# A change to a kernel

A Trainium2 kernel in raw Bass. Each change is traced through the code before it is run; then its result is given, and at the end why.

## The inputs

From the reference program:

~~~python
kernel_name = 'mk_seq_preln_d2_jaxref_r4_5c98be'
~~~

The reference program's inputs, by name, type and shape:

~~~text
L0_attn_x: float32 [8, 1024, 256]
L0_attn_Wq: float32 [256, 256]
L0_attn_Wk: float32 [256, 256]
L0_attn_Wv: float32 [256, 256]
L0_ffn_w_gate: float32 [704, 256]
L0_ffn_w_up: float32 [704, 256]
L0_ffn_w_down: float32 [256, 704]
L1_attn_Wq: float32 [256, 256]
L1_attn_bq: float32 [256]
L1_attn_Wk: float32 [256, 256]
L1_attn_bk: float32 [256]
L1_attn_Wv: float32 [256, 256]
L1_attn_bv: float32 [256]
L1_attn_Wo: float32 [256, 256]
L1_attn_bo: float32 [256]
L1_attn_proj: float32 [64, 16]
L1_attn_W1: float32 [1024, 256]
L1_attn_b1: float32 [1024]
L1_attn_W2: float32 [256, 1024]
L1_attn_b2: float32 [256]
L1_attn_g2: float32 [256]
L1_attn_be2: float32 [256]
L1_attn_g3: float32 [256]
L1_attn_be3: float32 [256]
L1_ffn_ln_gamma: float32 [256]
L1_ffn_ln_beta: float32 [256]
L1_ffn_fc1_q: int32 [256, 1024]
L1_ffn_fc1_scales: float32 [2, 1024]
L1_ffn_fc1_bias: float32 [1024]
L1_ffn_fc2_q: int32 [1024, 256]
L1_ffn_fc2_scales: float32 [8, 256]
L1_ffn_fc2_bias: float32 [256]
~~~

## The kernel

This version passes the check below. Parts that the changes do not touch are left out, as marked.

~~~python
import math
from contextlib import ExitStack
import numpy as np
import concourse.bass as bass
from concourse import mybir
F32 = mybir.dt.float32
F32R = mybir.dt.float32r
I32 = mybir.dt.int32
ALU = mybir.AluOpType
ACT = mybir.ActivationFunctionType
AX = mybir.AxisListType
P = 128
B, S, D = 8, 1024, 256
# ... lines 14 to 17 left out
BANK = 512
# ... lines 19 to 68 left out
        before = self.sem_scope, self.sems
# ... lines 70 to 102 left out
    def __init__(self, core, name, n, slots=1):
        self.core, self.blocks = core, n // BLK
# ... lines 105 to 130 left out
class Fp4Weights:
# ... lines 132 to 134 left out
        self.core, self.raw = core, raw
# ... lines 136 to 155 left out
    def vector(self, dve, tally, b, stage):
# ... lines 157 to 163 left out
        elif stage == 2:
# ... lines 165 to 191 left out
def make_constants(core, pool, made):
# ... lines 193 to 196 left out
    pool.affine_select(out=ident[:, :], in_=ident[:, :], compare_op=ALU.not_equal, fill=1.0,
# ... lines 198 to 202 left out
def attention_layer(core, dram, fp4_weights):
    nc = core.nc
    with ExitStack() as ctx:
        outer, core.ctx = core.ctx, ctx
# ... lines 207 to 228 left out
        ps_score = psum("a_ps_score", [P, 4 * BANK])
        ps_turn = [psum(f"a_ps_turn{s}", [P, BANK]) for s in range(2)]
        ps_out = [psum(f"a_ps_out{s}", [P, BANK]) for s in range(2)]
        core.ctx = outer
# ... lines 233 to 255 left out
        FILLS = [("q", 0), ("q", 1), ("v", 0), ("v", 1), ("q", 2), ("q", 3), ("v", 2), ("v", 3)]
# ... lines 257 to 265 left out
        def probs_at(i):
            return slice(BANK * (i // 2 % 2) if banks[i] == 1 else 0, None)
        def xn_fill(m):
            return m % 2, slice((m // 2) * BANK, (m // 2 + 1) * BANK)
        def proj_fill(m):
            bank = ps_score[:, (m % 4) * BANK:(m % 4 + 1) * BANK]
            what, n = FILLS[m]
            if what == "q":
                c, half = n % 2, n // 2
                return bank, part(qT, slice(None), c, slice(half * BANK, (half + 1) * BANK))
            return bank, tuple(e[:, 2 * n:2 * n + 2, :].rearrange("p t d -> p (t d)") for e in v)
        def probs_cols(i, k):
            return slice(k * BANK, min((i + 1) * P, (k + 1) * BANK))
# ... lines 279 to 286 left out
        def schedule(tile, front, skip_turn, order):
            def projections(b, begin, beside):
                for m in range(begin, len(FILLS)):
                    front(b, "p", m)
                    beside(m - 2)
                for i in range(2):
                    tile(b, "scores", i)
                    beside(len(FILLS) - 2 + i)
            def body(b, last):
# ... lines 296 to 306 left out
                for e in order.split():
# ... lines 308 to 311 left out
                    elif not last:
# ... lines 313 to 337 left out
        def _(pool):
# ... lines 339 to 341 left out
            pool.affine_select(out=mask[:, :], in_=mask[:, :], compare_op=ALU.is_ge, fill=MASKED,
# ... lines 343 to 368 left out
        def _(dve):
# ... lines 370 to 396 left out
            def tile(b, what, i):
                s = i % 2
                if what == "scores":
                    dve.wait_ge(score_done, b * TB + i + 1)
                    at = first_bank(i) * BANK
                    dve.tensor_reduce(neg_max[:, i:i + 1], ps_score[:, at:at + (i + 1) * P], AX.X, ALU.max, negate=True).then_inc(max_ready, 1)
                elif what == "turn":
# ... lines 404 to 409 left out
                elif what == "fp4":
                    fp4_weights.vector(dve, fp4_tally, b, i)
                elif what == "moments":
# ... lines 413 to 424 left out
                elif what == "weigh":
# ... lines 426 to 432 left out
            def front(b, what, m):
# ... lines 434 to 436 left out
                elif what == "w":
                    for c in range(KD):
                        dve.wait_ge(w_score_hi, c + 1)
                        dve.scalar_tensor_tensor(w_score[1][:, c, :], ps_score[:, c * BANK:c * BANK + D], D ** -0.5,
                                                 w_score[0][:, c, :].bitcast(F32), ALU.mult, ALU.subtract).then_inc(w_score_lo, 1)
                elif what == "t":
# ... lines 443 to 446 left out
                else:
                    bank, (hi, lo) = proj_fill(m)
                    dve.wait_ge(proj_hi, b * len(FILLS) + m + 1)
# ... lines 450 to 454 left out
        def _(act):
            def tile(b, what, i):
                s = i % 2
                if what == "scores":
# ... lines 459 to 461 left out
                    at = first_bank(i) * BANK
                    act.activation(probs[:, s, probs_at(i)][:, 0:(i + 1) * P], ps_score[:, at:at + (i + 1) * P],
                                   ACT.Exp, bias=neg_max[:, i:i + 1], accum_out=row_sum[:, i:i + 1]).then_inc(probs_ready, 1)
                elif what == "turn":
# ... lines 466 to 470 left out
                elif what == "fp4" and i == 1:
                    fp4_weights.scalar(act, b)
            def front(b, what, m):
# ... lines 474 to 478 left out
                elif what == "w":
                    for c in range(KD):
                        act.wait_ge(w_score_done, c + 1)
                        act.activation(w_score[0][:, c, :], ps_score[:, c * BANK:c * BANK + D], ACT.Copy,
                                       scale=D ** -0.5).then_inc(w_score_hi, 1)
                elif what == "t":
# ... lines 485 to 487 left out
                elif what == "p":
                    bank, (hi, lo) = proj_fill(m)
                    act.wait_ge(proj_done, b * len(FILLS) + m + 1)
# ... lines 491 to 493 left out
        def _(pe):
            def tile(b, what, i):
                s = i % 2
                if what == "scores":
                    at = first_bank(i) * BANK
                    if i < 4:
                        pe.wait_ge(proj_lo, b * len(FILLS) + 5 + i)
# ... lines 501 to 512 left out
                elif what == "turn":
# ... lines 514 to 520 left out
                elif what == "weigh":
# ... lines 522 to 527 left out
            def front(b, what, m):
                first = isinstance(b, int)
                if what == "w":
                    pe.wait_ge(weights_split, 8)
                    for c in range(KD):
                        for k in range(KD):
                            mm = product(pe, ps_score[:, c * BANK:c * BANK + D],
# ... lines 535 to 537 left out
                elif what == "t":
# ... lines 539 to 545 left out
                elif what == "p":
# ... lines 547 to 550 left out
                    if m >= 4:
                        pe.wait_ge(proj_lo, b * len(FILLS) + m - 3)
                    elif not first:
                        pe.wait_ge(probs_ready, b * TB - 1 + m // 2)
                    bank = proj_fill(m)[0]
                    what, n = FILLS[m]
                    if what == "q":
                        c, half = n % 2, n // 2
                        for k in range(KD):
                            mm = product(pe, bank, part(w_score, slice(None), k, slice(c * P, (c + 1) * P)),
                                         part(xnT, slice(None), k, slice(half * BANK, (half + 1) * BANK)),
# ... lines 562 to 570 left out
        core.ctx = outer
def wait_count(eng, sem, value):
    if not (isinstance(value, int) and value <= 0):
        eng.wait_ge(sem, value)
class Pipeline:
    def __init__(self, eng, turns, groups, unroll=2, between={}, fill={}):
        self.eng, self.turns, self.groups, self.unroll, self.between = eng, turns, groups, unroll, between
        self.fill = fill
        self.phases = [phase for group in groups for phase in group]
        self.depth = max(lag for lag, _ in self.phases)
    def group(self, g, s):
        for lag, run in self.groups[g]:
            if 0 <= s - lag < self.turns:
                run(s - lag, (s - lag) % self.unroll)
    def step(self, s):
        if s in self.fill:
            for lag, run in self.fill[s]:
                run(s - lag, (s - lag) % self.unroll)
        else:
            for g in range(len(self.groups)):
                self.group(g, s)
        if s in self.between:
            self.between[s]()
    def run(self, begin=0, end=None):
        turns, unroll = self.turns, self.unroll
        first = -(-max(self.depth + 2, begin) // unroll) * unroll
        last = turns - (turns - first) % unroll
        for s in range(begin, first):
            self.step(s)
        with self.eng.Fori(0, (last - first) // unroll) as i:
            for k in range(unroll):
                for lag, run in self.phases:
                    run(i * unroll + (first + k - lag), (k - lag) % unroll)
        for s in range(last, turns + self.depth if end is None else end):
            self.step(s)
def cross(ending, beginning, turn, hooks={}):
    for s in range(turn, turn + CROSSED):
        for g in range(len(ending.groups)):
            ending.group(g, s)
            beginning.group(g, s - turn)
            if (s, g) in hooks:
                hooks[s, g]()
    beginning.run(begin=CROSSED)
def all_but_last(turns, run):
    def phase(t, s):
        if not (isinstance(t, int) and t == turns - 1):
            run(t, s)
    return phase
def pipeline(eng, turns, phases, unroll=2, between={}, fill={}):
    Pipeline(eng, turns, [phases], unroll, between, fill).run()
def fp4_layer(core, dram, weights, performer_raw, ready):
    nc = core.nc
    with ExitStack() as ctx:
        outer, core.ctx = core.ctx, ctx
        sbuf, psum, sem = core.sbuf, core.psum, core.sem
        x, ident = core.x, core.ident
        def pair(name, shape):
            return tuple(sbuf(f"f_{name}_{e}", shape, F32R) for e in ("hi", "lo"))
        gate_w, up_w = pair("gate_w", [P, KD, FF]), pair("up_w", [P, KD, FF])
        down_w = pair("down_w", [P, KF, D])
        fills = []
        full = KF - KF % 4
        for raw_w, w in ((weights.gate, gate_w), (weights.up, up_w)):
            for c in range(KD):
                for r0, r1 in ((0, full), (full, KF)):
                    moves = [(raw_w[0:min(P, FF - r * P), r, c * P:(c + 1) * P], (r - r0) * P) for r in range(r0, r1)]
                    c0, c1 = r0 * P, min(FF, r1 * P)
                    fills.append((moves, P, c1 - c0, part(w, slice(None), c, slice(c0, c1))))
        for r in range(KF - 1):
            moves = [(weights.down[:, c, r * P:(r + 1) * P], c * P) for c in range(D // P)]
            fills.append((moves, P, D, part(down_w, slice(None), r)))
        moves = [(weights.down[:, c, FF - P:FF], c * P) for c in range(D // P)]
        fills.append((moves, P, D, part(down_w, slice(None), KF - 1)))
        core.ctx = ctx
        N = T // G
        SLOTS = 3
        n_q = [sbuf(f"f_n_q{s}", [P, G * D]) for s in range(SLOTS)]
        h_q = [sbuf(f"f_h_q{s}", [P, G * FF]) for s in range(SLOTS)]
        n_fp4 = Fp4(core, "f_n", G * D, SLOTS)
        h_fp4 = Fp4(core, "f_h", G * FF, SLOTS)
        n_T = [pair(f"n_T{s}", [P, G * KD * P]) for s in range(SLOTS)]
        h_T = [pair(f"h_T{j}", [P, KF * P]) for j in range(G)]
        silu = sbuf("f_silu", [P, G, FF])
        ps_gate = psum("f_ps_gate", [P, 2, BANK])
        ps_up = psum("f_ps_up", [P, 2, BANK])
        ps_n = psum("f_ps_n", [P, G * KD * P])
        ps_h = psum("f_ps_h", [P, 2 * BANK])
        ps_down = psum("f_ps_down", [P, G * D])
        ps_w = [ps_gate[:, a, :] for a in range(2)] + [ps_up[:, a, :] for a in range(2)]
        ps_w_down = [ps_h[:, a * D:(a + 1) * D] for a in range(4)] + [ps_down[:, a * D:(a + 1) * D] for a in range(2)]
        WIDE_FILLS, FILLS = 4 * KD, 4 * KD + KF
        last_moments, last_var_eps = Moments(core, "f_last", TB), sbuf("f_last_var_eps", [P, TB])
        last, first = slice((B - 1) * TB, B * TB), slice(0, TB)
        first_moments, first_var_eps = Moments(core, "f_first", TB), sbuf("f_first_var_eps", [P, TB])
        def bank_of(n):
            return ps_w[n % 4] if n < WIDE_FILLS else ps_w_down[n - WIDE_FILLS]
        core.ctx = outer
        w_turned, w_hi, w_lo = sem("f_w_turned"), sem("f_w_hi"), sem("f_w_lo")
        last_step, last_var_ready, last_rstd_ready = sem("f_last_step"), sem("f_last_var_ready"), sem("f_last_rstd_ready")
        n_step, h_step = sem("f_n_step"), sem("f_h_step")
        n_round_step, h_round_step = sem("f_n_round_step"), sem("f_h_round_step")
        n_made, n_stepped = sem("f_n_made"), sem("f_n_stepped")
        h_stepped = sem("f_h_stepped")
        n_scaled, n_divided, n_rounded, n_quantised = (sem(f"f_n_{e}") for e in ("scaled", "divided", "rounded", "quantised"))
        h_scaled, h_divided, h_rounded, h_quantised = (sem(f"f_h_{e}") for e in ("scaled", "divided", "rounded", "quantised"))
        n_turned, n_hi, n_lo = sem("f_n_turned"), sem("f_n_hi"), sem("f_n_lo")
        h_turned, h_hi, h_lo = sem("f_h_turned"), sem("f_h_hi"), sem("f_h_lo")
        gate_done, up_done = sem("f_gate_done"), sem("f_up_done")
        silu_ready, h_ready = sem("f_silu_ready"), sem("f_h_ready")
        down_done, x_updated = sem("f_down_done"), sem("f_x_updated")
        ready.name_sems()
        first_step, first_var_ready, first_rstd_ready = sem("f_first_step"), sem("f_first_var_ready"), sem("f_first_rstd_ready")
        block = ctx.enter_context(nc.Block())
        @block.sync
        def _(sync):
            sync.wait_ge(w_turned, FILLS)
            performer_raw.load(sync, dram)
        @block.gpsimd
        def _(pool):
            core.clear_finished(pool)
            def clear_raw():
                pool.wait_ge(w_turned, FILLS)
                performer_raw.clear(pool)
            def last_roots():
                pool.wait_ge(last_var_ready, 1)
                pool.tensor_tensor(core.rstd[:, last], last_var_eps[:, :], core.minus_half[:, :], ALU.pow).then_inc(last_rstd_ready, 1)
                pool.wait_ge(last_rstd_ready, 1)
                pool.tensor_tensor(core.shift[:, last], core.mean[:, last], core.rstd[:, last], ALU.mult).then_inc(last_rstd_ready, 1)
            def first_roots():
                pool.wait_ge(first_var_ready, 1)
                pool.tensor_tensor(core.rstd[:, first], first_var_eps[:, :], core.minus_half[:, :], ALU.pow).then_inc(first_rstd_ready, 1)
                ready.constants(pool)
            def divide_n(t, s):
                pool.wait_ge(n_scaled, t + 1)
                n_fp4.divide(pool, n_q[s][:, :], s).then_inc(n_divided, 1)
            def restore_n(t, s):
                pool.wait_ge(n_rounded, t + 1)
                n_fp4.restore(pool, n_q[s][:, :], s).then_inc(n_quantised, 1)
            def divide_h(t, s):
                pool.wait_ge(h_scaled, t + 1)
                h_fp4.divide(pool, h_q[s][:, :], s).then_inc(h_divided, 1)
            def restore_h(t, s):
                pool.wait_ge(h_rounded, t + 1)
                h_fp4.restore(pool, h_q[s][:, :], s).then_inc(h_quantised, 1)
            pipeline(pool, N, [(6, divide_h), (6, restore_h), (3, restore_n), (2, divide_n)], SLOTS,
                     between={7: clear_raw, 8: last_roots, N + 5: first_roots})
            pool.wait_ge(first_rstd_ready, 1)
        @block.vector
        def _(dve):
            n_tally, h_tally = Tally(dve, n_step, 4), Tally(dve, h_step, 4)
            n_round, h_round = Tally(dve, n_round_step, 1), Tally(dve, h_round_step, 1)
            def scales_n(t, s):
                n_tally.turn(t)
                dve.wait_ge(n_made, t + 1)
                n_fp4.scales(dve, n_tally, n_q[s][:, :], s)
                n_tally.wait()
                n_tally.close()
                dve.sem_inc(n_scaled, 1)
            def round_n(t, s):
                n_round.turn(t)
                dve.wait_ge(n_stepped, t + 1)
                n_fp4.round(dve, n_round, n_q[s][:, :]).then_inc(n_rounded, 1)
                n_round.close()
            def multiply(j):
                def phase(t, s):
                    dve.wait_ge(silu_ready, G * t + j + 1)
                    dve.wait_ge(up_done, G * t + j + 1)
                    wait_count(dve, h_turned, G * (t - SLOTS + 1))
                    dve.tensor_tensor(h_q[s][:, j * FF:(j + 1) * FF].rearrange("p (a n) -> p a n", a=2), ps_up[:, :, 0:FH],
                                      silu[:, j, :].rearrange("p (a n) -> p a n", a=2), ALU.mult).then_inc(h_ready, 1)
                return phase
            def scales_h(t, s):
                h_tally.turn(t)
                dve.wait_ge(h_ready, G * t + G)
                h_fp4.scales(dve, h_tally, h_q[s][:, :], s)
                h_tally.wait()
                h_tally.close()
                dve.sem_inc(h_scaled, 1)
            def round_h(t, s):
                h_round.turn(t)
                dve.wait_ge(h_stepped, t + 1)
                h_fp4.round(dve, h_round, h_q[s][:, :]).then_inc(h_rounded, 1)
                h_round.close()
            def add_down(t, s):
                dve.wait_ge(down_done, G * (t + 1))
                xt = x[:, bass.ds(G * t, G), :]
                dve.tensor_tensor(xt, ps_down[:, :].rearrange("p (j d) -> p j d", j=G), xt,
                                  ALU.add).then_inc(x_updated, 1)
            def split_n(t, s):
                dve.wait_ge(n_hi, t + 1)
                dve.tensor_tensor(n_T[s][1][:, :], ps_n[:, :], n_T[s][0][:, :].bitcast(F32), ALU.subtract).then_inc(n_lo, 1)
            def split_h(j):
                def phase(t, s):
                    dve.wait_ge(h_hi, G * t + j + 1)
                    hi, lo = h_T[j]
                    dve.tensor_tensor(lo[:, :], ps_h[:, 0:KF * P], hi[:, :].bitcast(F32), ALU.subtract).then_inc(h_lo, 1)
                return phase
            def low_weights(*ns):
                def run():
                    for n in ns:
                        moves, rows, cols, w = fills[n]
                        dve.wait_ge(w_hi, n + 1 if n < WIDE_FILLS else FILLS)
                        dve.tensor_tensor(w[1], bank_of(n)[0:rows, 0:cols], w[0].bitcast(F32), ALU.subtract).then_inc(w_lo, 1)
                    if n == FILLS - 1:
                        dve.wait_ge(w_lo, FILLS)
                        dve.memset(down_w[1][0:FL, KF - 1, :].bitcast(F32), 0.0).then_inc(w_lo, 1)
                        dve.memset(down_w[0][0:FL, KF - 1, :].bitcast(F32), 0.0).then_inc(w_lo, 1)
                return run
            def last_statistics():
                step = Tally(dve, last_step, last_moments.steps)
                last_moments.take(dve, step, [x[:, j, :] for j in range((B - 1) * TB, B * TB)])
                last_moments.combine(dve, step, last_var_eps[:, :], EPS, mean=core.mean[:, last], sign=-1).then_inc(last_var_ready, 1)
                step.close()
            def first_statistics():
                step = Tally(dve, first_step, first_moments.steps)
                dve.wait_ge(x_updated, TB // G)
                first_moments.take(dve, step, [x[:, j, :] for j in range(TB)])
                first_moments.combine(dve, step, first_var_eps[:, :], EPS, mean=core.mean[:, first]).then_inc(first_var_ready, 1)
                step.close()
            pipeline(dve, N, [(8, add_down), (4, split_n), (7, split_h(0)), (3, round_n), (6, round_h), (5, multiply(0)),
# ... lines 791 to 800 stand in the diff
            dve.wait_ge(ready.proj_step, 3)
        @block.scalar
        def _(act):
            def high_n(t, s):
                act.wait_ge(n_turned, t + 1)
                wait_count(act, up_done, G * (t - SLOTS + 1))
                act.activation(n_T[s][0][:, :], ps_n[:, :], ACT.Copy).then_inc(n_hi, 1)
            def gate(j):
                def phase(t, s):
                    act.wait_ge(gate_done, G * t + j + 1)
                    wait_count(act, h_ready, G * (t - 1) + j + 1)
                    act.activation(silu[:, j, :].rearrange("p (a n) -> p a n", a=2), ps_gate[:, :, 0:FH],
                                   ACT.Silu).then_inc(silu_ready, 1)
                return phase
            def high_h(j):
                def phase(t, s):
                    act.wait_ge(h_turned, G * t + j + 1)
                    wait_count(act, down_done, G * (t - 1) + j + 1)
                    act.activation(h_T[j][0][:, :], ps_h[:, 0:KF * P], ACT.Copy).then_inc(h_hi, 1)
                return phase
            def steps_n(t, s):
                act.wait_ge(n_divided, t + 1)
                wait_count(act, n_rounded, t)
                n_fp4.steps(act, n_q[s][:, :]).then_inc(n_stepped, 1)
            def steps_h(t, s):
                act.wait_ge(h_divided, t + 1)
                wait_count(act, h_rounded, t)
                h_fp4.steps(act, h_q[s][:, :]).then_inc(h_stepped, 1)
            def normalise(t, s):
                wait_count(act, n_turned, t - SLOTS + 1)
                for j in range(G):
                    tile = bass.ds(G * t + j, 1)
                    mm = act.activation(n_q[s][:, j * D:(j + 1) * D], x[:, G * t + j, :], ACT.Identity,
                                        scale=core.rstd[:, tile], bias=core.shift[:, tile])
                mm.then_inc(n_made, 1)
            def high_weights(*ns):
                def run():
                    for n in ns:
                        moves, rows, cols, w = fills[n]
                        act.wait_ge(w_turned, n + 1 if n < WIDE_FILLS else FILLS)
                        act.activation(w[0], bank_of(n)[0:rows, 0:cols], ACT.Copy).then_inc(w_hi, 1)
                return run
            pipeline(act, N, [(4, high_n), (7, high_h(0)), (3, steps_n), (5, gate(0)), (6, steps_h), (7, high_h(1)),
                              (1, normalise), (5, gate(1))], SLOTS,
                     fill={6: [(4, high_n), (5, gate(0)), (3, steps_n), (6, steps_h), (1, normalise), (5, gate(1))]},
                     between={1: high_weights(0, 1, 2, 3), 3: high_weights(4, 5, 6, 7),
                              5: high_weights(*range(WIDE_FILLS, FILLS)), 9: lambda: act.wait_ge(last_rstd_ready, 2),
                              N + 5: lambda: ready.high(act)})
        @block.tensor
        def _(pe):
            def turn_n(t, s):
                pe.wait_ge(n_quantised, t + 1)
                wait_count(pe, n_lo, t)
                for j in range(G):
                    for c in range(KD):
                        k = j * KD + c
                        mm = pe.transpose(ps_n[:, k * P:(k + 1) * P],
                                          n_q[s][:, j * D + c * P:j * D + (c + 1) * P], ident[:, :])
                mm.then_inc(n_turned, 1)
            def widen(j, which):
# ... lines 861 to 867 stand in the diff
                        for c in range(KD):
                            k = j * KD + c
                            mm = product(pe, ps[:, a, 0:FH], part(n_T[s], slice(None), slice(k * P, (k + 1) * P)),
                                         part(w, slice(None), c, slice(a * FH, (a + 1) * FH)),
                                         start=(c == 0), stop=(c == KD - 1))
                    mm.then_inc(done, 1)
                return phase
            def turn_h(j):
                def phase(t, s):
                    if isinstance(t, int) and t == 0:
                        pe.wait_ge(w_lo, FILLS)
                    pe.wait_ge(h_quantised, t + 1)
                    wait_count(pe, h_lo, G * t + j)
                    for c in range(KF):
                        at = j * FF + min(c * P, FF - P)
                        mm = pe.transpose(ps_h[:, c * P:(c + 1) * P], h_q[s][:, at:at + P], ident[:, :])
                    mm.then_inc(h_turned, 1)
                return phase
            def narrow(j):
                def phase(t, s):
                    if j == 0:
                        if isinstance(t, int) and t == 0:
                            pe.wait_ge(w_lo, FILLS + 2)
                        wait_count(pe, x_updated, t)
                    pe.wait_ge(h_lo, G * t + j + 1)
                    out = ps_down[:, j * D:(j + 1) * D]
                    for c in range(KF):
                        mm = product(pe, out, part(h_T[j], slice(None), slice(c * P, (c + 1) * P)), part(down_w, slice(None), c),
                                     start=(c == 0), stop=(c == KF - 1))
                    mm.then_inc(down_done, 1)
                return phase
            def turn_weights(*ns):
                for n in ns:
                    moves, rows, cols, w = fills[n]
                    if n < WIDE_FILLS:
                        wait_count(pe, w_lo, n - 3)
                    for src, at in moves:
                        mm = pe.transpose(bank_of(n)[0:rows, at:at + src.shape[0]], src, ident[0:src.shape[0], 0:src.shape[0]])
                    mm.then_inc(w_turned, 1)
            def late(s):
                return [(5, widen(0, 0)), (5, widen(0, 1)), (4, turn_n)] + [(7, turn_h(0)), (7, turn_h(1))][:2 * (s == 7)]
            turn_weights(*range(WIDE_FILLS))
            pipeline(pe, N, [(4, turn_n), (7, turn_h(0)), (5, widen(0, 0)), (5, widen(0, 1)), (7, turn_h(1)),
                             (5, widen(1, 0)), (7, narrow(0)), (5, widen(1, 1)), (7, narrow(1))], SLOTS,
                     fill={5: late(5) + [(5, widen(1, 0)), (5, widen(1, 1))], 6: late(6) + [(5, widen(1, 0)), (5, widen(1, 1))],
                           7: late(7) + [(5, widen(1, 0)), (7, narrow(0)), (5, widen(1, 1)), (7, narrow(1))]},
                     between={4: lambda: turn_weights(*range(WIDE_FILLS, FILLS))})
        core.ctx = outer
    core.release_finished()
HEADS, DH, M = 16, 16, 64
KEPS = 1e-4
PAIRS = HEADS // 2
VW = DH + 1
HC = HEADS // KD
STORED = 16 * B * TB // 4 + 1
class PerformerRaw:
    FREE = 4 * KD * D
    ROWS = FREE + 2 * HEADS * M
    def __init__(self, raw):
        self.w = raw[:, 0:self.FREE].rearrange("p (n c d) -> p n c d", n=4, c=KD)
        self.proj = raw[:, self.FREE:self.FREE + HC * M]
        self.qf = [raw[:, self.FREE + s * HEADS * M:self.FREE + (s + 1) * HEADS * M] for s in range(2)]
        self.bv = raw[:, self.ROWS:self.ROWS + D]
        self.bias = {n: raw[:, self.ROWS + D + k * KD:self.ROWS + D + (k + 1) * KD] for k, n in enumerate("kq")}
    def name_sems(self, core):
        self.loaded, self.cleared = core.sem("p_loaded"), core.sem("p_cleared")
        self.LOADS = len("kvqo") + len("kq") + 1 + HC
    def clear(self, pool):
        pool.memset(self.proj[:, :], 0.0).then_inc(self.cleared, 1)
    def load(self, sync, dram):
        for k, n in enumerate("kvqo"):
            sync.dma_start(self.w[:, k], dram[f"p_w{n}T"].rearrange("(c p) o -> p c o", p=P)).then_inc(self.loaded, 16)
        for n in "kq":
            sync.dma_start(self.bias[n][:, :], dram[f"p_b{n}"]).then_inc(self.loaded, 16)
        sync.dma_start(self.bv[:, :], dram["p_bv"].partition_broadcast(P)).then_inc(self.loaded, 16)
        sync.wait_ge(self.cleared, 1)
        for h in range(HC):
            sync.dma_start(self.proj[h * DH:(h + 1) * DH, h * M:(h + 1) * M], dram["p_projT"]).then_inc(self.loaded, 16)
class PerformerReady:
    def __init__(self, core, raw, ctx):
        self.core, self.raw = core, raw
        self.first_half, self.second_half = (ctx.enter_context(ExitStack()) for _ in range(2))
        outer, core.ctx = core.ctx, self.first_half
        sbuf = core.sbuf
        def pair(name, shape):
            return tuple(sbuf(f"{name}_{e}", shape, F32R) for e in ("hi", "lo"))
        self.w = {n: pair(f"p_w{n}", [P, KD, D]) for n in "kvq"}
        self.attn = [self.kept(f"p_attn{s}", [P, 2, D]) for s in range(2)]
        self.wo = self.kept_pair("p_wo", [P, KD, D])
        self.proj = pair("p_proj", [P, HC * M])
        self.square_sum = sbuf("p_square_sum", [P, KD, HEADS])
        self.keps = sbuf("p_keps", [P, P])
        self.ones = sbuf("p_ones", [HEADS, P])
        self.weights = (self.w["k"], self.w["v"], self.w["q"], self.wo)
        core.ctx = outer
    def kept(self, name, shape, dtype=F32):
        return self.second_half.enter_context(self.core.nc.sbuf_tensor(name, shape, dtype, side="right"))
    def kept_pair(self, name, shape):
        return tuple(self.kept(f"{name}_{e}", shape, F32R) for e in ("hi", "lo"))
    def name_sems(self):
        self.raw.name_sems(self.core)
        self.made, self.w_hi, self.w_lo, self.proj_step = (self.core.sem(f"p_{e}") for e in ("made", "w_hi", "w_lo", "proj_step"))
    def constants(self, pool):
        keps, ones, square_sum, made = self.keps, self.ones, self.square_sum, self.made
        pool.memset(keps[:, :], KEPS).then_inc(made, 1)
        pool.memset(ones[:, :], 1.0).then_inc(made, 1)
        pool.memset(square_sum[:, :, :], 0.0).then_inc(made, 1)
        pool.wait_ge(made, 3)
        for c in range(KD):
            pool.memset(square_sum[:, c, c * HC:(c + 1) * HC], 0.5 * DH ** -0.5).then_inc(made, 1)
        pool.wait_ge(made, 3 + KD)
        for c in range(KD):
            part_c = square_sum[:, c, c * HC:(c + 1) * HC]
            pool.affine_select(out=part_c, in_=part_c, compare_op=ALU.is_ge, fill=0.0, base=0,
                               pattern=[[-DH, HC]], channel_multiplier=1).then_inc(made, 1)
            pool.wait_ge(made, 4 + KD + 2 * c)
            pool.affine_select(out=part_c, in_=part_c, compare_op=ALU.is_ge, fill=0.0, base=DH - 1,
                               pattern=[[DH, HC]], channel_multiplier=-1).then_inc(made, 1)
        pool.wait_ge(made, 3 + 3 * KD)
    def split_proj(self, dve):
        step, raw = Tally(dve, self.proj_step), self.raw
        dve.wait_ge(raw.loaded, 16 * raw.LOADS)
        step.add(dve.tensor_scalar(raw.proj[:, :], raw.proj[:, :], DH ** -0.25, None, ALU.mult))
        step.wait()
        split(dve, part(self.proj, slice(None)), raw.proj[:, :], step)
    def low(self, dve, *ks):
        for k in ks:
            to = self.weights[k]
            dve.wait_ge(self.w_hi, k + 1)
            dve.tensor_tensor(to[1][:, :, :], self.raw.w[:, k], to[0][:, :, :].bitcast(F32), ALU.subtract).then_inc(self.w_lo, 1)
# ... lines 998 to 1001 left out
def performer_layer(core, dram, attn_dram, out_dram, raw, mlp_raw, ready):
    nc = core.nc
    outer = core.ctx
    with ExitStack() as ctx:
        first_half, second_half, banks = ready.first_half, ready.second_half, ctx.enter_context(ExitStack())
        core.ctx = first_half
# ... lines 1008 to 1014 left out
        core.ctx = first_half
# ... lines 1016 to 1020 left out
        squares = sbuf("p_squares", [P, 2, KD, BANK])
# ... lines 1022 to 1037 left out
        core.ctx = banks
        ps_turn = psum("p_ps_turn", [P, 2 * BANK])
        ps_feat = [psum(f"p_ps_feat{s}", [P, 2 * BANK]) for s in range(2)]
        ps_a = psum("p_ps_a", [P, BANK])
        ps_b = psum("p_ps_b", [P, BANK])
# ... lines 1043 to 1045 left out
        core.ctx = ctx
        mlp_layer = PerformerMlp(core, dram, attn_dram, out_dram, mlp_raw)
        core.ctx = outer
# ... lines 1049 to 1120 left out
        def bank_of(fill):
            half, c = fill // 2, fill % 2
            return (ps_feat[half][:, c * BANK:(c + 1) * BANK], slice(half * BANK, (half + 1) * BANK), c)
# ... lines 1124 to 1134 left out
        def _(dve):
# ... lines 1136 to 1155 left out
            def split_proj(b, k, fill):
                bank, cols, c = bank_of(fill)
                dve.wait_ge(kq_hi, b * 8 + 4 * k + fill + 1)
                dve.scalar_tensor_tensor(kqT[1][:, c, cols], bank, bias["kq"[k]][:, c:c + 1],
                                         kqT[0][:, c, cols].bitcast(F32), ALU.add, ALU.subtract).then_inc(kq_lo, 1)
            def front(b, what, m):
                if what == "t":
                    half, c = m // 2, m % 2
                    cols = slice(half * BANK, (half + 1) * BANK)
                    dve.wait_ge(nT_hi, b * 4 + m + 1)
                    dve.tensor_tensor(nT[1][:, c, cols], ps_turn[:, c * BANK:(c + 1) * BANK],
                                      nT[0][:, c, cols].bitcast(F32), ALU.subtract).then_inc(nT_lo, 1)
                elif what == "k":
                    split_proj(b, 0, m)
                elif what == "v":
# ... lines 1171 to 1175 left out
                elif what == "s" and m == 1:
# ... lines 1177 to 1179 left out
                elif what == "f":
# ... lines 1181 to 1271 left out
        def _(act):
            act.sem_inc(attn_copied, 1)
            def project(b, k, fill):
                bank, cols, c = bank_of(fill)
                act.wait_ge(proj_done, b * 12 + 8 * k + fill + 1)
                act.activation(kqT[0][:, c, cols], bank, ACT.Identity, bias=bias["kq"[k]][:, c:c + 1])
                act.activation(squares[:, fill // 2, c, :], bank, ACT.Square,
                               bias=bias["kq"[k]][:, c:c + 1]).then_inc(kq_hi, 1)
            def front(b, what, m):
                if what == "t":
                    half, c = m // 2, m % 2
                    act.wait_ge(n_turned, b * 4 + m + 1)
                    act.activation(nT[0][:, c, half * BANK:(half + 1) * BANK], ps_turn[:, c * BANK:(c + 1) * BANK],
                                   ACT.Copy).then_inc(nT_hi, 1)
                elif what == "k":
                    project(b, 0, m)
                elif what == "f":
# ... lines 1289 to 1310 left out
            def tail(b, last):
                for fill in range(4):
                    project(b, 1, fill)
# ... lines 1314 to 1325 left out
        def _(pe):
            def project(name, fill):
                bank, cols, c = bank_of(fill)
# ... lines 1329 to 1340 left out
            def features(i):
                for c in range(KD):
                    mm = product(pe, ps_feat[i % 2][:, c * BANK:(c + 1) * BANK],
                                 part(kqT, slice(None), c, slice(i * P, (i + 1) * P)), part(proj, slice(None)))
                return mm
            def front(b, what, m, b_out, slot):
                if what == "t":
# ... lines 1348 to 1351 left out
                    elif b_out is not None:
                        pe.wait_ge(qfT_ready, b * TB)
                    for j in range(4):
                        mm = pe.transpose(ps_turn[:, c * BANK + j * P:c * BANK + (j + 1) * P],
                                          n[:, 4 * half + j, c * P:(c + 1) * P], ident[:, :])
                    mm.then_inc(n_turned, 1)
                elif what == "k":
                    pe.wait_ge(nT_lo, b * 4 + 2 * (m // 2) + 2)
                    project("k", m)
                elif what == "v":
# ... lines 1362 to 1369 left out
                elif what == "s":
# ... lines 1371 to 1373 left out
                elif what == "f":
# ... lines 1375 to 1411 left out
            def tail(b, last):
                for fill in range(2):
                    pe.wait_ge(kf_copied, b * TB + TB - 1)
                    project("q", fill)
# ... lines 1416 to 1457 left out
        core.ctx = outer
# ... lines 1459 to 1467 left out
UNITS = 8
class Mlp:
    def __init__(self, core, name, func, lead=0, base=0):
        def pair(n, shape):
            return tuple(core.sbuf(f"{name}_{n}_{e}", shape, F32R) for e in ("hi", "lo"))
        self.core, self.name, self.func, self.pair = core, name, func, pair
# ... lines 1474 to 1491 left out
    def allocate_first(self):
        core, name = self.core, self.name
        self.n = [core.sbuf(f"{name}_n{s}", [P, GM, D]) for s in range(2)]
        self.h = core.sbuf(f"{name}_h", [P, KD, BANK])
        self.h2 = [self.pair(f"h{s}", [P, KD, BANK]) for s in range(2)]
    def allocate_second(self):
        core, name = self.core, self.name
        self.a = [core.sbuf(f"{name}_a{s}", [P, BANK]) for s in range(RING)]
        self.a2 = self.pair("a", [P, FC, BANK])
    def allocate_psum(self):
        core, name = self.core, self.name
        self.ps_n = core.psum(f"{name}_ps_n", [P, KD * BANK])
        self.ps_wide = [core.psum(f"{name}_ps_wide{s}", [P, BANK]) for s in range(2)]
        self.ps_z = [core.psum(f"{name}_ps_z{s}", [P, GM * D]) for s in range(2)]
    def name_sems(self):
        core, name = self.core, self.name
        self.w_ready, self.w_hi, self.w_lo = (core.sem(f"{name}_w_{e}") for e in ("ready", "hi", "lo"))
# ... lines 1509 to 1520 left out
    def await_wide(self, pe):
        pe.wait_ge(self.w_lo, 1)
    def await_narrow(self, pe, f):
        if f == 0:
            pe.wait_ge(self.w_lo, 2)
    def tensor(self, pe):
        ident, base = self.core.ident, self.base
        def turn_n(t, s):
            u = t + base
            pe.wait_ge(self.n_ready, u + 1)
            for c in range(KD):
                wait_count(pe, self.h_ready, KD * (u - 1) + c + 1)
                for j in range(GM):
                    mm = pe.transpose(self.ps_n[:, c * BANK + j * P:c * BANK + (j + 1) * P],
                                      self.n[s][:, j, c * P:(c + 1) * P], ident[:, :])
                mm.then_inc(self.n_turned, 1)
        def widen(f):
            def phase(t, s):
                u = t + base
                if f == 0:
                    if isinstance(t, int) and t == 0:
                        self.await_wide(pe)
                    pe.wait_ge(self.h_lo, KD * (u + 1))
                wait_count(pe, self.a_ready, FC * u + f - 1)
                bank, cols = self.ps_wide[f % 2][:, :], slice(f * P, (f + 1) * P)
                for c in range(KD):
                    (hi, lo), h = self.wide_weights[c], part(self.h2[s], slice(None), c)
                    if lo is None:
                        pe.matmul(bank, hi[:, cols], h[0], start=(c == 0), stop=False)
                        mm = pe.matmul(bank, hi[:, cols], h[1], start=False, stop=(c == KD - 1))
                    else:
                        mm = product(pe, bank, (hi[:, cols], lo[:, cols]), h, start=(c == 0), stop=(c == KD - 1))
                mm.then_inc(self.wide_done, 1)
            return phase
        def narrow(f):
            def phase(t, s):
                u = t + base
                if isinstance(t, int) and t == 0:
                    self.await_narrow(pe, f)
                if f == 0:
                    wait_count(pe, self.z_read, u - 1)
                pe.wait_ge(self.a_lo, FC * u + f + 1)
                w_hi, w_lo = self.narrow_weights
                for j in range(GM):
                    hi, lo = part(self.a2, slice(None), f, slice(j * P, (j + 1) * P))
                    z = self.ps_z[s][:, j * D:(j + 1) * D]
                    for k, (a, w) in enumerate(((hi, w_hi), (hi, w_lo), (lo, w_hi))):
                        mm = pe.matmul(z, a, w[:, f, :], start=(f == 0 and k == 0 and j % 2 == 0),
                                       stop=(f == FC - 1 and k == 2),
                                       skip_group_check=True)
                    if f == 0 and self.residual is not None:
                        for c in range(KD):
                            for h in part(self.h2[s], slice(None), c, slice(j * P, (j + 1) * P)):
                                pe.matmul(z[:, c * P:(c + 1) * P], h, self.residual[:, :], start=False, stop=False,
                                          skip_group_check=True)
                mm.then_inc(self.z_added, 1)
            return phase
        groups = []
        for f in range(FC):
            groups.append([(self.N, turn_n)] if f == 2 else [])
            groups[f].append((self.WIDE, widen(f)))
            groups[f].append((self.WIDE if f >= BEHIND else self.WIDE + 1, narrow((f - BEHIND) % FC)))
# ... lines 1583 to 1588 left out
    def scalar(self, act, beside=()):
# ... lines 1590 to 1592 left out
        def scale_n(t, s):
# ... lines 1594 to 1596 left out
            for c in range(KD):
                act.wait_ge(self.n_turned, KD * u + c + 1)
                wait_count(act, self.h_lo, KD * (u - 1) + c + 1)
                act.activation(self.h[:, c, :], self.ps_n[:, c * BANK:(c + 1) * BANK], ACT.Identity,
# ... lines 1601 to 1619 left out
    def low_weights(self, dve, k, w):
        hi, lo = (self.w1, self.w2)[k]
        dve.wait_ge(self.w_hi, k + 1)
        dve.tensor_tensor(lo[:, :, :], w, hi[:, :, :].bitcast(F32), ALU.subtract).then_inc(self.w_lo, 1)
# ... lines 1624 to 1655 left out
class PerformerMlp:
    def __init__(self, core, dram, attn_dram, out_dram, raw):
        self.core, self.dram, self.attn_dram, self.raw = core, dram, attn_dram, raw
# ... lines 1659 to 1672 left out
        core.side = "right"
        self.o = [sbuf(f"m_o{s}", [P, GM, D]) for s in range(2)]
        mlp.allocate_second()
        core.side = "left"
# ... lines 1677 to 1710 left out
    def load_rest(self, sync):
# ... lines 1712 to 1715 left out
        sync.wait_ge(self.mlp.w_lo, 2)
# ... lines 1717 to 1719 left out
    def gpsimd(self, pool):
        core, mlp, x, attn, o = self.core, self.mlp, self.core.x, self.attn, self.o
# ... lines 1722 to 1744 left out
        steps = Pipeline(pool, NM, [[(mlp.Z + 1, all_but_last(NM, gain_o)), (0, bias_attn), (1, roots_y), (1, residual_x)],
                                    [(mlp.Z, all_but_last(NM, roots_o))]],
                         between={0: lambda: pool.wait_ge(self.vectors_loaded, 16 * 6)})
# ... lines 1748 to 1750 left out
    class Vector:
        def __init__(self, layer, dve):
# ... lines 1753 to 1787 left out
            self.steps = Pipeline(dve, NM, [[(wide, mlp.split_a(dve, 0, 1)), (1, add_attn)],
# ... lines 1789 to 1792 left out
                                  between={4 + k: lambda k=k: self.next.invert_units(2 * k, 2 * k + 1) for k in range(UNITS // 2)})
            self.take_last, self.update_last = (lambda: take_z(NM - 1, (NM - 1) % 2)), (lambda: update_x(NM - 1, (NM - 1) % 2))
        def slot(self, i):
# ... lines 1796 to 1802 left out
            elif i == 1:
                mlp.low_weights(dve, 0, layer.raw.w1[:, :, :])
            elif i == 2:
                dve.wait_ge(layer.w2_loaded, 16)
                dve.sem_inc(mlp.w_ready, 1)
            elif i == 3:
                self.steps.step(1)
            elif i == 4:
                mlp.low_weights(dve, 1, layer.raw.w2[:, :, :])
            elif i == 6:
                dve.wait_ge(layer.vectors_loaded, 16 * 6)
                self.steps.step(2)
        def rest(self):
# ... lines 1816 to 1818 left out
            self.next.steps.between[CROSSED] = self.update_last
            cross(self.steps, self.next.steps, TURN, hooks)
    class Scalar:
# ... lines 1822 to 1858 left out
        def slot(self, i):
# ... lines 1860 to 1863 left out
            elif i == 1:
                self.steps.step(0)
            elif i == 2:
                mlp.high_weights(act, 1, layer.raw.w2[:, :, :])
            elif i == 4:
                self.steps.step(1)
            elif i == 6:
# ... lines 1871 to 1904 left out
class DequantisedMlp:
    def __init__(self, before, out_dram):
        self.before, self.core, self.out_dram = before, before.core, out_dram
# ... lines 1908 to 1916 left out
        before, mlp, raw = self.before, self.mlp, self.before.raw
# ... lines 1918 to 1943 left out
        before, dram, half = self.before, self.before.dram, FC // 2
# ... lines 1945 to 1959 left out
        core, x, var, root = self.core, self.core.x, self.var, self.root
# ... lines 1961 to 1971 left out
    class Vector:
        def __init__(self, layer, dve):
# ... lines 1974 to 2016 left out
            self.steps = Pipeline(dve, NM, [[(wide, mlp.split_a(dve, 0, 1)), (0, statistics)],
# ... lines 2018 to 2020 left out
                                            [(wide, mlp.split_a(dve, 5, 6, 7))]], between={})
# ... lines 2022 to 2125 left out
        core = Core(nc, ctx)
# ... lines 2127 to 2131 left out
        core.finished = core.next_sems()
# ... lines 2133 to 2147 left out
~~~

## The check

Each version is built for the chip and then run in the instruction-level simulator with its race detector on. The run must end, and the outputs must be finite and agree with the reference within bounds. A version can fail by a data race, a semaphore race, a deadlock, NaN or inf, wrong values, a read of memory that it has not written, or a refusal by the build. The simulator fills memory that was never written with NaN and refuses most reads of bytes that still belong to an earlier tile. The race detector takes semaphore waits and drains, with what follows from them, as order. Queue order serves between TensorE's matmuls and transposes, except in the row-tile case below; on another engine it does not order a compute instruction's write after an earlier compute instruction's read, whatever the distance. It also counts as data races, when nothing orders them, two engines on one PSUM bank and 32-partition quadrant, reads included; two matmuls from different row tiles of one tiling mode into one bank and quadrant; and two Pool instructions in which different Q7 cores both read or both write the same 16 partitions, the cores being counted from each operand's start partition. A wait on an engine's compute instruction covers its earlier compute instructions. Most reads of SBUF or PSUM bytes last written under another tensor's name are refused, padding included.

## Change 1, to the kernel above

~~~diff
--- before.py
+++ after.py
@@ -791,10 +791,11 @@
                               (7, split_h(1)), (2, scales_n), (5, multiply(1)), (5, scales_h)], SLOTS,
                      fill={N + 5: [(8, add_down), (7, split_h(0)), (7, lambda t, s: ready.split_proj(dve)), (6, round_h), (7, split_h(1))],
                            N + 6: [(8, add_down), (7, split_h(0)), (7, lambda t, s: ready.low(dve, 0, 1, 2)), (7, split_h(1))],
+                           4: [(4, split_n), (4, lambda t, s: low_weights(4, 5, 6, 7)()), (3, round_n), (2, scales_n)],
                            5: [(4, split_n), (3, round_n), (5, lambda t, s: last_statistics()), (5, multiply(0)), (2, scales_n),
                                (5, multiply(1)), (5, scales_h)],
                            6: [(4, split_n), (3, round_n), (5, multiply(0)), (6, round_h), (2, scales_n), (5, multiply(1)), (5, scales_h)]},
-                     between={2: low_weights(0, 1, 2, 3), 3: low_weights(4, 5, 6, 7), 5: low_weights(*range(WIDE_FILLS, FILLS)),
+                     between={2: low_weights(0, 1, 2, 3), 5: low_weights(*range(WIDE_FILLS, FILLS)),
                               N + 5: first_statistics, N + 6: lambda: ready.low(dve, 3)})
             dve.wait_ge(first_var_ready, 1)
             dve.wait_ge(ready.w_lo, len(ready.weights))
@@ -861,7 +862,7 @@
                 w, ps, done, read = ((gate_w, ps_gate, gate_done, silu_ready), (up_w, ps_up, up_done, h_ready))[which]
                 def phase(t, s):
                     if isinstance(t, int) and t == 0:
-                        pe.wait_ge(w_lo, WIDE_FILLS)
+                        pe.wait_ge(w_lo, WIDE_FILLS // 2 * (which + 1))
                     pe.wait_ge(n_lo, t + 1)
                     wait_count(pe, read, G * t + j)
                     for a in range(2):
~~~

### Trace

1. Hunks in order.
 - DVE `fill` gains key 4: `split_n`, then `low_weights(4, 5, 6, 7)`, `round_n`, `scales_n`. It touches `ps_n`, `n_T`, the four `ps_w` banks, `up_w`, `w_hi`, `w_lo` and `n_lo`.
 - DVE `between` loses key 3, which was `low_weights(4, 5, 6, 7)`.
 - PE `widen`: the t = 0 wait on `w_lo` goes from `WIDE_FILLS` to `WIDE_FILLS // 2 * (which + 1)`. With `KD` = 2, `WIDE_FILLS` = `4 * KD` = 8, so gate (which = 0) waits for 4 and up (which = 1) for 8.

2. Does the new fill drop or duplicate a DVE phase at step 4? `depth` is 8 and unroll is 3, so `first` = ceil(10/3)·3 = 12, and step 4 goes through `step`, where `s in self.fill` replaces the groups. By the bounds test, the ordinary phases at s = 4 are those with lag at most 4: `split_n` t = 0, `round_n` t = 1 and `scales_n` t = 2. Lags 5, 6, 7 and 8 give negative t. The fill lists those three in the same order, plus the lambda, whose t and s are ignored. The set matches and each turn still runs once.

3. Which fills do the two gate values cover? The `fills` loop takes gate first: c = 0 gives fills 0 and 1, c = 1 gives 2 and 3. Up takes 4 to 7. `low_weights` increments `w_lo` once per fill in order, so `w_lo` = 4 means both halves of `gate_w` are split, and 8 means `up_w` is too. As to the weight operands, `product(..., part(w, ...))` for which = 0 reads only `gate_w`, so the wait for 4 is enough.

4. Can the later position of fills 4 to 7 cause a cycle?
 - PE runs `turn_weights(*range(WIDE_FILLS))` first. For n = 4..7, `wait_count(pe, w_lo, n - 3)` needs 1..4, which come from DVE `between` 2.
 - ACT runs `high_weights(4, 5, 6, 7)` at `between` 3, needing only `w_turned`.
 - ACT `high_n` t = 0 comes in its step 4, and `split_n` waits on `n_hi` >= 1. It needs `n_turned` from PE's `turn_n` t = 0, which needs no `w_lo`.
 - DVE then reaches fills 4..7 with `w_hi` = 8 available.
 
 Nothing in this chain needs `w_lo` above 4 before DVE supplies it, so there is no deadlock here.

5. The other resource behind the old wait is PSUM. `ps_w` = [`ps_gate` 0, `ps_gate` 1, `ps_up` 0, `ps_up` 1] and `bank_of(n)` is `ps_w[n % 4]`. Fill 4 therefore sits in `ps_gate[:, 0, :]`, fill 5 in `ps_gate[:, 1, :]`, and fills 6 and 7 in the `ps_up` banks. So up weights are parked in gate banks. `low_weights` reads `bank_of(n)[0:rows, 0:cols]` on DVE with rows = 128.

6. Is PE's first write to `ps_gate` ordered after those DVE reads? PE at step 4 issues `turn_n` t = 0, then `turn_weights(8..)`, which takes no `w_lo` wait and goes to `ps_h` and `ps_down`. Step 5 is `late(5)`, whose first entry is `widen(0, 0)` at t = 0. Its waits are:
 - `pe.wait_ge(w_lo, 4)`, met by fills 0..3 and already passed by `turn_weights` for n = 7;
 - `pe.wait_ge(n_lo, 1)`, met by `split_n` t = 0;
 - `wait_count(pe, read, 0)`, which emits nothing.
 
 Then `product(pe, ps[:, a, 0:FH], ...)` writes `ps_gate` bank 0, then bank 1.

7. Could `n_lo` >= 1 close it? A wait on an engine's compute instruction covers its earlier compute instructions. Before the change, fills 4..7 ran at the end of DVE step 3, ahead of `split_n`. In the new list, `(4, split_n)` comes first and the lambda second. `n_lo` = 1 therefore covers only `w_lo` = 4, and the reads of fills 4 and 5 come after it in DVE order.

 ACT's reads of those banks are covered: `high_weights(4..7)` precede `high_n` t = 0, whose `n_hi` is awaited by `split_n`. The DVE reads have no such link to PE.

8. So DVE's `tensor_tensor` for fill 4 reads `ps_gate[:, 0, :]` over all partitions while PE may already write it; fill 5 and `a` = 1 do the same in bank 1. The Trainium skill's PSUM page says the hardware does not arbitrate TensorE writes against VectorE reads in one bank and quadrant and raises a collision. The order can also flip, so that `up_w` low would be computed from gate products.

9. The up side: `widen(0, 1)` waits for `w_lo` 8, after fills 6 and 7 are read from `ps_up`, so that half is ordered. `widen(1, 0)` comes later on PE, behind that same wait.

10. Weighing: no cycle, no build issue and no unwritten operand showed. The unordered pair on the `ps_gate` banks exists on every schedule, since neither `w_lo` >= 4 nor `n_lo` >= 1 covers the reads of fills 4 and 5. Wrong `up_w` values are a possible consequence, met later than the detector's report. The forecast is a data race between PE `widen(0, 0)` at t = 0 and DVE `low_weights` on fill 4 or 5.

Verdict before the run: it fails with a data race (chance of passing: 3 in 100).

### Result

The version failed with a data race.

~~~text
PsumBankConflict: PSUM bank conflict (core 0): PE WRITE(f_ps_gate) and the earlier DVE READ(f_ps_gate) both use PSUM bank 0, partitions 0-31, and nothing orders them: the earlier instruction is DVE instruction #683 and engine PE is only synchronized with DVE instructions through #682.
Prior Instruction I-2081 : DVE TensorTensor wait:S[f_w_hi]>=5 out=[dt.float32r@f_up_w_lo_set:[[1408, 128], [1, 512]]] in=[dt.float32@f_ps_gate_set:[[1024, 128], [1, 512]], dt.float32@f_up_w_hi_set:[[1408, 128], [1, 512]]] op=AluOpType.subtract  update:S[f_w_lo]++1
Current Instruction I-3525 :  PE Matmult wait:S[f_n_lo]>=1 out=[dt.float32@f_ps_gate_set:[[1024, 128], [1, 352]]] in=[dt.float32r@f_gate_w_hi_set:[[1408, 128], [1, 352]], dt.float32r@f_n_T0_hi_set:[[512, 128], [1, 128]]] start_tensor_calc=True stop_tensor_calc=False tile_size=(128, 128) tile_position=(0, 0) 
~~~

## Trying a fix

Steps 5 to 8 found this: the message's DVE read, `w_hi` >= 5 in bank 0, is fill 4, and the PE matmul waiting on `n_lo` >= 1 is `widen(0, 0)`. Fill 5 repeats it in bank 1. The gate wait must therefore count fills 4 and 5, giving 6.

~~~diff
--- before.py
+++ after.py
@@ -863,5 +863,5 @@
                 def phase(t, s):
                     if isinstance(t, int) and t == 0:
-                        pe.wait_ge(w_lo, WIDE_FILLS // 2 * (which + 1))
+                        pe.wait_ge(w_lo, WIDE_FILLS - 2 * (1 - which))
                     pe.wait_ge(n_lo, t + 1)
                     wait_count(pe, read, G * t + j)
~~~

The gate wait becomes 6 and the up wait stays 8, so each PE write follows the DVE reads of its own banks, and the gate product still need not wait for fills 6 and 7. DVE supplies 6 in its step 4 from ACT's `between` 3, before PE's step 5 is needed, so no cycle appears. The small remaining risk is another unordered pair exposed by the moved fills. Chance of passing: 94 in 100.

The patched version passed the check.

The run confirms that gate's wait for 6 and up's for 8 end without a race or deadlock and with values in bounds; the patched version was not run on a chip. It cures the fault by ordering fills 4 and 5 before gate's first write. Given up is gate's start on `w_lo` 4, though not its overlap with fills 6 and 7. No other place needs mending in the printed lines.

## Why change 1 failed

The rule comes from the check and the Trainium skill's PSUM page: two engines on one bank and quadrant need an order between them, whichever operands they want. In the passing kernel `w_lo` >= `WIDE_FILLS` gave it, and `low_weights(4, 5, 6, 7)` also stood ahead of `split_n`.

On a chip nothing orders the pair either; if they overlap, the page gives `PSUM_COLLISION` and wrong data, or gate products overwrite fill 4 before its read (not run).

The trace in hindsight. Steps 5 to 7 decided it: fill 4 in `ps_gate[:, 0, :]`, the wait for 4 already met, and `n_lo` signalled before the lambda. #682 against #683 is `split_n` against the next read. Step 10 names fill 4 or 5; the message reports fill 4.

The passing run of the patched version bears out step 9, whose up wait stayed at 8, and step 4's absence of a cycle, there with gate waiting for 6. Step 1's `KD` = 2 and, in step 3, the bodies of `product` and `part` are not in the printed lines.

To carry over. When a wait is lowered because fewer results are needed, check also which accesses it ordered before a later access to the same bytes or PSUM bank, above all where scratch is placed modulo a bank count, and whether the remaining semaphore is signalled before or after the moved accesses.
